# A change to a kernel

A Trainium2 kernel in Tile for eight cores. Each change is traced through the code before it is run; then its result is given, and at the end why.

## The inputs

From the reference program:

~~~python
kernel_name = 'mk_adaln_d2_jaxref_r8_2eeb36'
~~~

The reference program's inputs, by name, type and shape, before any split over the cores:

~~~text
L0_attn_x: bfloat16 [16, 512, 128]
L0_attn_Wq: bfloat16 [128, 512]
L0_attn_Wk: bfloat16 [128, 512]
L0_attn_Wv: bfloat16 [128, 512]
L0_attn_Wout: bfloat16 [512, 128]
L0_attn_bout: bfloat16 [128]
L0_ffn_w_gate: bfloat16 [128, 8]
L0_ffn_w_expert: bfloat16 [128, 128]
L0_ffn_b_expert: bfloat16 [128]
L0_c: bfloat16 [16, 128]
L0_wmod: bfloat16 [128, 768]
L1_attn_Wq: bfloat16 [128, 128]
L1_attn_Wk: bfloat16 [128, 128]
L1_attn_Wv: bfloat16 [128, 128]
L1_attn_bias_table: bfloat16 [255, 16]
L1_attn_ln_gamma: bfloat16 [128]
L1_attn_ln_beta: bfloat16 [128]
L1_ffn_w_router: bfloat16 [128, 8]
L1_ffn_w_gating: bfloat16 [128, 8]
L1_ffn_w_gate: bfloat16 [8, 128, 512]
L1_ffn_w_up: bfloat16 [8, 128, 512]
L1_ffn_w_down: bfloat16 [8, 512, 128]
L1_c: bfloat16 [16, 128]
L1_wmod: bfloat16 [128, 768]
~~~

## The kernel

This version passes the check below.

~~~python
import numpy as np
import ml_dtypes
import concourse.bass as bass
import concourse.tile as tile
from concourse import mybir
F32 = mybir.dt.float32
BF = mybir.dt.bfloat16
AF = mybir.ActivationFunctionType
OP = mybir.AluOpType
AX = mybir.AxisListType
GROUP = [list(range(8))]
FORCE = 0.0
def input_shard_spec():
    return {}
def _consts():
    ident = np.eye(128, dtype=np.float32)
    ustrict = np.triu(np.ones((128, 128), np.float32), 1)
    ones = np.ones((128, 128), np.float32)
    e0 = np.zeros((128, 128), np.float32)
    e0[0, :] = 1.0
    anti = ident[::-1].copy()
    return np.concatenate([ident, ustrict, ones, e0, anti], axis=1).astype(ml_dtypes.bfloat16)
def _consts32():
    out = np.zeros((128, 16), np.float32)
    for p in range(128):
        out[p, (p // 8) % 4] = 1.0
    out[:, 4:12] = 8.0 - np.arange(8)[None, :]
    out[:, 12:16] = -0.5
    return out
def cols(k):
    return slice(256 * (k // 2) + k % 2, 256 * (k // 2) + 256, 2)
def chain(*gens):
    for g in gens:
        yield from g
def merge(main, *sides, drain=True):
    live = [list(x) + [None] * (3 - len(x)) for x in sides]
    def turn():
        for x in list(live):
            for _ in range(x[1]):
                r = next(x[0], END)
                if r is END:
                    if x[2] is None:
                        live.remove(x)
                        break
                    x[0], x[2] = x[2], None
                elif r is IDLE and x[2] is not None:
                    if next(x[2], END) is END:
                        x[2] = None
    for _ in main:
        turn()
    while live and drain:
        turn()
IDLE, END = "idle", "end"
def slow(g):
    for _ in g:
        yield
        yield
def wait(n):
    for _ in range(n):
        yield IDLE
class Kern:
    safe = False
    def __init__(self, tc, ins, out):
        self.tc, self.nc, self.ins, self.out = tc, tc.nc, ins, out
    def sb(self, shape, dt, name, pool=None):
        return (pool or self.sp).tile(shape, dt, name=name)
    def tmp(self, shape, dt, tag, bufs=1):
        return self.wp.tile(shape, dt, name=tag, tag=tag, bufs=bufs)
    def dn(self, name):
        return name + "_safe" if self.safe else name
    def b4(self):
        return self.wp.tile([128, 2080], BF, name="b4", tag="b4", bufs=9)
    def mm(self, shape, dt=F32):
        return self.pp.tile(shape, dt, name="mm", tag="mm", bufs=2)
    def st(self, shape=(128, 2, 512), dt=F32):
        return self.pp.tile(list(shape), dt, name="st", tag="st", bufs=3)
    def dma(self, out, in_, eng=None):
        return (eng or self.nc.sync).dma_start(out=out, in_=in_)
    def setup(self):
        nc, ins, v, g = self.nc, self.ins, self.nc.vector, self.nc.gpsimd
        sb, dma = self.sb, self.dma
        self.mhalf = sb([128, 4], F32, "mhalf")
        g.memset(self.mhalf[:], -0.5)
        warm = self.b4()[:, 0:512]
        v.memset(warm, 0.0)
        wps = self.mm([128, 512])
        for _ in range(12):
            nc.tensor.matmul(wps[:], lhsT=warm[:, 0:128], rhs=warm, start=True, stop=True)
        nc.scalar.preload_act_table_set("exp_and_others")
        cw = nc.inline_tensor(_consts(), name=self.dn("cst_bf"))
        cst = sb([128, 640], BF, "cst")
        dma(cst[:], cw[:, :], nc.scalar)
        self.ident, self.ustrict, self.ones, self.e0, self.anti = (cst[:, i * 128:(i + 1) * 128] for i in range(5))
        self.wmod = [sb([128, 768], BF, f"wmod{l}") for l in range(2)]
        dma(self.wmod[0][:, 0:256], ins["L0_wmod"][:, 0:256], nc.scalar)
        pid = self.pid = nc.sync.partition_id()
        self.x0 = []
        def loadx(s):
            x0 = sb([128, 4, 128], BF, f"x0_{s}")
            src = ins["L0_attn_x"][:, :, :][bass.ds(pid + 8 * s, 1), :, :]
            dma(x0[:].rearrange("p (kk j) d -> p kk (j d)", j=2), src.rearrange("o (kk p j) d -> (o p) kk (j d)", kk=2, j=2))
            self.x0.append(x0)
        def load(name, shape, src, eng=None):
            t = sb(shape, BF, name)
            dma(t[:], src, eng)
            return t
        loadx(0)
        cc = sb([128, 4], BF, "cc")
        for l in range(2):
            src = ins[f"L{l}_c"][:, :].rearrange("(s r) d -> r d s", s=2)[bass.ds(pid, 1), :, :]
            dma(cc[:, 2 * l:2 * l + 2], src.rearrange("o d s -> (o d) s"))
        self.wq = load("wq", [128, 512], ins["L0_attn_Wq"][:, :], nc.scalar)
        self.wk = load("wk", [128, 512], ins["L0_attn_Wk"][:, :], nc.scalar)
        self.wv = load("wv", [128, 512], ins["L0_attn_Wv"][:, :])
        loadx(1)
        dma(self.wmod[0][:, 256:768], ins["L0_wmod"][:, 256:768])
        dma(self.wmod[1][:], ins["L1_wmod"][:, :])
        cw32 = nc.inline_tensor(_consts32(), name=self.dn("cst_f32"))
        c32 = sb([128, 16], F32, "c32")
        dma(c32[:], cw32[:, :])
        self.hmask = c32[:, 0:4]
        self.erank = c32[:, 4:12]
        rm = nc.inline_tensor(np.tril(np.ones((8, 8), np.float32), -1).reshape(8, 1, 8), name=self.dn("rmask_t"))
        self.rmask = sb([128, 8], F32, "rmask")
        dma(self.rmask[:], rm[:, :, :][bass.ds(pid, 1), :, :].rearrange("o a r -> (o a) r").to_broadcast([128, 8]))
        self.wout = load("wout", [128, 4, 128], ins["L0_attn_Wout"][:, :].rearrange("(c p) d -> p c d", p=128))
        self.wg0 = load("wg0", [128, 8], ins["L0_ffn_w_gate"][:, :])
        self.we0 = load("we0", [128, 128], ins["L0_ffn_w_expert"][:, :])
        def loadrow(name, n=128):
            t = sb([128, n], BF, name + "_r")
            dma(t[:], ins[name][:].unsqueeze(0).to_broadcast([128, n]))
            return t
        self.bout = loadrow("L0_attn_bout")
        self.be0 = loadrow("L0_ffn_b_expert")
        self.w1 = {n: load(f"w1{n}", [128, 128], ins[f"L1_attn_W{n}"][:, :]) for n in "qkv"}
        tab = self.tab = sb([128, 2, 16], BF, "tab")
        g.memset(tab[:], 0.0)
        bt = ins["L1_attn_bias_table"]
        dma(tab[:, 0, :], bt[0:128, :])
        dma(tab[0:127, 1, :], bt[128:255, :])
        self.gam = loadrow("L1_attn_ln_gamma")
        self.bet = loadrow("L1_attn_ln_beta")
        wr = sb([128, 16], BF, "wr")
        dma(wr[:, 0:8], ins["L1_ffn_w_router"][:, :])
        dma(wr[:, 8:16], ins["L1_ffn_w_gating"][:, :])
        self.wr = wr
        self.tbrow = sb([128, 16], BF, "tbrow")
        dma(self.tbrow[:], bt[254:255, :].to_broadcast([128, 16]))
        e1 = sb([128, 4], F32, "sc_e")
        nc.scalar.activation(e1[:], cc[:], AF.Exp, scale=-1.0)
        v.tensor_scalar(e1[:], e1[:], 1.0, None, OP.add)
        v.reciprocal(e1[:], e1[:])
        self.sc = sb([128, 4], BF, "sc")
        v.tensor_tensor(self.sc[:], cc[:], e1[:], OP.mult)
        self.modP = [sb([128, 6, 2], F32, f"modP{l}") for l in range(2)]
        self.modcols(0, 0, 2)
        self.vaug0 = []
        for s in range(2):
            t = self.b4()[:].rearrange("p (c h d) -> p c h d", c=4, h=8)
            g.memset(t[:, :, :, 64:65], 1.0)
            self.vaug0.append(t)
    def modcols(self, l, a, b):
        nc, v = self.nc, self.nc.vector
        ps = self.mm([128, 6, 2])
        for i in range(a, b):
            nc.tensor.matmul(ps[:, i, :], lhsT=self.wmod[l][:, i * 128:(i + 1) * 128], rhs=self.sc[:, 2 * l:2 * l + 2], start=True, stop=True)
        m = self.modP[l]
        v.tensor_copy(m[:, a:b, :], ps[:, a:b, :])
        for i in (1, 4):
            if a <= i < b:
                v.tensor_scalar(m[:, i, :], m[:, i, :], 1.0, None, OP.add)
    def gates(self, s):
        nc, v, g, sb, sc = self.nc, self.nc.vector, self.nc.gpsimd, self.sb, self.sc
        ps = self.mm([128, 3, 128])
        for i, (l, idx) in enumerate(((0, 2), (0, 5), (1, 2))):
            nc.tensor.matmul(ps[:, i, :], lhsT=sc[:, 2 * l + s:2 * l + s + 1].to_broadcast([128, 128]), rhs=self.wmod[l][:, idx * 128:(idx + 1) * 128], start=True, stop=True)
        raw = self.tmp([128, 3, 128], F32, "gBr")
        v.tensor_copy(raw[:], ps[:])
        yield
        gB = self.tmp([128, 3, 128], F32, "gB", 2)
        self.clamp(gB[:], raw[:], [128, 3, 128], "gBt")
        yield
        wo = sb([128, 4, 128], BF, f"woutG{s}")
        g.tensor_tensor(wo[:], self.wout[:], gB[:, 0, :].unsqueeze(1).to_broadcast([128, 4, 128]), OP.mult)
        b0 = self.tmp([128, 128], BF, "bias0")
        g.tensor_tensor(b0[:], self.bout[:], gB[:, 0, :], OP.mult)
        x0b = sb([128, 4, 128], F32, f"x0b{s}")
        g.tensor_tensor(x0b[:], self.x0[s][:], b0[:].unsqueeze(1).to_broadcast([128, 4, 128]), OP.add)
        yield
        we = sb([128, 128], BF, f"weG{s}")
        g.tensor_tensor(we[:], self.we0[:], gB[:, 1, :], OP.mult)
        b1 = sb([128, 128], BF, f"bias1{s}")
        g.tensor_tensor(b1[:], self.be0[:], gB[:, 1, :], OP.mult)
        yield
        gg = sb([128, 128], F32, f"gg{s}")
        g.tensor_tensor(gg[:], self.gam[:], gB[:, 2, :], OP.mult)
        gbt = sb([128, 128], F32, f"gbt{s}")
        g.tensor_tensor(gbt[:], self.bet[:], gB[:, 2, :], OP.mult)
        self.woutG.append(wo)
        self.x0b.append(x0b)
        self.weG.append(we)
        self.bias1.append(b1)
        self.gg.append(gg)
        self.gbeta.append(gbt)
        yield
    def setup2(self):
        self.woutG, self.weG, self.x0b, self.bias1, self.gg, self.gbeta = [], [], [], [], [], []
        self.modcols(0, 2, 6)
        yield
        yield from self.gates(0)
    def setup3(self):
        nc, ins, v, g = self.nc, self.ins, self.nc.vector, self.nc.gpsimd
        sb, dma, sc = self.sb, self.dma, self.sc
        self.modcols(1, 0, 6)
        yield
        self.vaug1, self.vb = [], []
        for s in range(2):
            t = sb([128, 4, 16, 32], BF, f"vaug1_{s}")
            g.memset(t[:], 0.0)
            g.memset(t[:, :, :, 8:9], 1.0)
            self.vaug1.append(t)
            t = sb([128, 2, 16, 32], BF, f"vb_{s}")
            g.memset(t[:], 0.0)
            self.vb.append(t)
        self.w1T = {}
        for n in "qkv":
            ps = self.mm([128, 128], BF)
            nc.tensor.transpose(ps[:], self.w1[n][:], self.ident)
            t = sb([128, 128], BF, f"w1T{n}")
            if n == "v":
                v.tensor_copy(t[:].rearrange("p (s b d) -> p s b d", s=4, b=4), ps[:].rearrange("p (b s d) -> p s b d", s=4, b=4))
            else:
                v.tensor_copy(t[:], ps[:])
            self.w1T[n] = t
            yield
        yield from self.gates(1)
        self.gbP = sb([128, 2], F32, "gbP")
        self.clamp(self.gbP[:], self.modP[1][:, 5, :], [128, 2], "gbPt")
        ps = self.mm([16, 2, 128], BF)
        for i in range(2):
            nc.tensor.transpose(ps[:, i, :], self.tab[:, i, :], self.ident)
        ext = sb([16, 512], BF, "ext")
        g.memset(ext[:], 0.0)
        t254 = sb([16, 1], F32, "t254")
        v.tensor_copy(t254[:], ps[:, 1, 126:127])
        v.tensor_scalar(ext[:, 0:255], ps[:].rearrange("h a b -> h (a b)")[:, 0:255], t254[:], None, OP.subtract)
        extd = nc.dram_tensor(self.dn("extd"), [16, 512], BF)
        dma(extd[:, :], ext[:])
        TB = sb([128, 16, 384], BF, "TB")
        ed = extd[:, :]
        dma(TB[:], bass.AP(ed.tensor, 0, [[1, 128], [512, 16], [1, 384]]))
        self.TB = TB
        t254p = sb([128, 4, 4, 8], BF, "t254p")
        g.tensor_copy(t254p[:], self.tbrow[:].rearrange("p (b s) -> p s b", s=4).unsqueeze(3).to_broadcast([128, 4, 4, 8]))
        self.t254p = t254p
        yield
    def clamp(self, out, in_, shape, name):
        v = self.nc.vector
        a = self.tmp(shape, F32, name + "a")
        b = self.tmp(shape, F32, name + "b")
        v.tensor_scalar(a[:], in_, 0.0, 2.0, OP.is_ge, OP.mult)
        v.scalar_tensor_tensor(b[:], in_, -1.0, in_, OP.mult, OP.max)
        v.tensor_scalar(b[:], b[:], 0.25, None, OP.max)
        v.scalar_tensor_tensor(out, a[:], -1.0, b[:], OP.add, OP.mult)
    def load_late(self, after):
        ins = self.ins
        E = mybir.EngineType
        for name, shape, src in (
            ("wg", [128, 8, 512], ins["L1_ffn_w_gate"][:, :, :].rearrange("e h f -> h e f")),
            ("wu", [128, 8, 512], ins["L1_ffn_w_up"][:, :, :].rearrange("e h f -> h e f")),
            ("wd", [128, 8, 4, 128], ins["L1_ffn_w_down"][:, :, :].rearrange("e (c p) h -> p e c h", p=128)),
        ):
            t = self.sb(shape, BF, name)
            d = self.dma(t[:], src)
            self.after(d, after)
            setattr(self, name, t)
    def after(self, a, b):
        self.tc.add_manual_dep(a.ins, b.ins.name, mybir.DependencyInfo(mybir.DependencyClass.NoSync, mybir.DependencyReason.DATA), reason="order")
    def stats(self, xt, mv, rs, z, name, first=None):
        nc, v, g = self.nc, self.nc.vector, self.nc.gpsimd
        st = self.sb([128, 2, 6], F32, f"{name}_st{z}")
        ks = slice(2 * z, 2 * z + 2)
        for k in range(2):
            i = v.bn_stats(st[:, k, :], xt[:, 2 * z + k, :])
            if first is not None:
                self.after(i, first)
        for k in range(2):
            v.bn_aggr(mv[:, 2 * z + k, :], st[:, k, :])
        g.tensor_scalar(rs[:, ks], mv[:, ks, 1], 1e-5, None, OP.add)
        g.tensor_tensor(rs[:, ks], rs[:, ks], self.mhalf[:, 0:2], OP.pow)
    def ln_mod_T(self, xt, l, s, which, name, first=None, lat=4, on_act=False):
        nc, v = self.nc, self.nc.vector
        mv = self.sb([128, 4, 2], F32, name + "_mv")
        rs = self.sb([128, 4], F32, name + "_rs")
        xn = self.tmp([128, 4, 128], BF, "xn", 2)
        for z in range(2):
            self.stats(xt, mv, rs, z, name, first)
            if lat:
                yield IDLE
        for k in range(4):
            v.tensor_scalar(xn[:, k, :], xt[:, k, :], mv[:, k, 0:1], rs[:, k:k + 1], OP.subtract, OP.mult)
        yield from wait(max(lat - 2, 0))
        hT = self.sb([128, 512], BF, name + "_hT")
        m = self.modP[l]
        sc, sh = m[:, 3 * which + 1, s:s + 1], m[:, 3 * which, s:s + 1]
        for kk in range(2):
            ps = self.mm([128, 2, 128], BF)
            for j in range(2):
                nc.tensor.transpose(ps[:, j, :], xn[:, 2 * kk + j, :], self.ident)
            o = hT[:, 256 * kk:256 * kk + 256].rearrange("d (p j) -> d j p", j=2)
            if on_act and kk == 1:
                nc.scalar.activation(o, ps[:], AF.Identity, bias=sh, scale=sc)
            else:
                v.tensor_scalar(o, ps[:], sc, sh, OP.mult, OP.add)
            yield
        return hT
    def l0_shift(self, qT, kT):
        return None
    def l1_shift(self, q1, km):
        return None
    def shift(self, out, neg, h, n):
        pass
    def l0_pre(self, s):
        nc, v = self.nc, self.nc.vector
        hT = yield from self.ln_mod_T(self.x0[s], 0, s, 0, f"l0a{s}", self.first_exp if s else None, 4 if s else 0)
        qT, kT = (self.b4()[:, 0:2048].rearrange("p (m t) -> p m t", m=4) for _ in range(2))
        self.q0[s], self.k0[s] = qT, kT
        def qk(m):
            for w, t in ((self.wq, qT), (self.wk, kT)):
                ps = self.mm([128, 512])
                nc.tensor.matmul(ps[:], lhsT=w[:, m * 128:(m + 1) * 128], rhs=hT[:], start=True, stop=True)
                if w is self.wk and (s == 0 or m == 0):
                    nc.scalar.copy(t[:, m, :], ps[:])
                else:
                    v.tensor_copy(t[:, m, :], ps[:])
                yield
        yield from qk(0)
        for c in range(4):
            ps = self.mm([128, 512])
            nc.tensor.matmul(ps[:], lhsT=hT[:, c * 128:(c + 1) * 128], rhs=self.wv[:], start=True, stop=True)
            v.tensor_copy(self.vaug0[s][:, c, :, 0:64], ps[:].rearrange("p (h d) -> p h d", h=8))
            yield
        self.rest[s] = chain(*(qk(m) for m in range(1, 4)))
        if s == 0:
            yield from self.rest[s]
    def l0_attn(self, s):
        nc, v = self.nc, self.nc.vector
        qT, kT, va = self.q0[s], self.k0[s], self.vaug0[s]
        rec = self.rec[:, s, 0:32].rearrange("p (h k) -> p h k", k=4)
        on = self.b4()[:, 0:2048].rearrange("p (k f) -> p k f", k=4)
        self.on[s] = on
        Ps, acc = {}, None
        shift = self.l0_shift(qT, kT)
        for i in range(18):
            if i < 16:
                m, c = i // 4, i % 4
                st = self.st()
                for a in range(2):
                    nc.tensor.matmul(st[:, a, :], lhsT=kT[64 * a:64 * a + 64, m, c * 128:(c + 1) * 128], rhs=qT[64 * a:64 * a + 64, m, :], start=True, stop=not self.safe)
                    self.shift(st[:, a, :], shift, 2 * m + a, 8)
                P = Ps[i] = self.wp.tile([128, 2, 512], BF, name="P", tag="P", bufs=7)
                e = nc.scalar.activation(P[:], st[:], AF.Exp, scale=0.125)
                if self.first_exp is None:
                    self.first_exp = e
            yield
            if i >= 2:
                m, c = (i - 2) // 4, (i - 2) % 4
                P = Ps.pop(i - 2)
                if c == 0:
                    acc = self.st()
                for a in range(2):
                    for k in range(4):
                        nc.tensor.matmul(acc[:, a, k * 65:k * 65 + 65], lhsT=P[:, a, cols(k)], rhs=va[:, c, 2 * m + a, :], start=(c == 0 and k == 0), stop=(c == 3), skip_group_check=True)
                if c == 3 and m == 3:
                    for a in range(2):
                        av = acc[:, a, 0:260].rearrange("p (k d) -> p k d", d=65)
                        v.reciprocal(rec[:, 6 + a, :], av[:, :, 64])
                        v.tensor_tensor(on[:, :, 384 + a * 64:448 + a * 64], av[:, :, 0:64], rec[:, 6 + a, :].unsqueeze(2).to_broadcast([128, 4, 64]), OP.mult)
                elif c == 3:
                    raw = self.tmp([128, 2, 4, 65], F32, "raw", 2)
                    v.tensor_copy(raw[:].rearrange("p a k d -> p a (k d)"), acc[:, :, 0:260])
                    v.reciprocal(rec[:, 2 * m:2 * m + 2, :], raw[:, :, :, 64])
                    g = nc.gpsimd
                    for a in range(2):
                        g.tensor_tensor(on[:, :, m * 128 + a * 64:m * 128 + a * 64 + 64], raw[:, a, :, 0:64], rec[:, 2 * m + a, :].unsqueeze(2).to_broadcast([128, 4, 64]), OP.mult)
            yield
    def l0_post(self, s):
        nc, v = self.nc, self.nc.vector
        on = self.on[s]
        oT = self.b4()[:, 0:2048].rearrange("p (m k t) -> p m k t", m=4, k=4)
        for m in range(4):
            if m == 3:
                yield from wait(3 - s)
            ps = self.mm([128, 4, 128], BF)
            for k in range(4):
                nc.tensor.transpose(ps[:, k, :], on[:, k, m * 128:(m + 1) * 128], self.ident)
            v.tensor_copy(oT[:, m, :, :], ps[:])
            if s or m == 1:
                yield
        x1 = self.x0b[s]
        for z in range(2):
            ps = self.mm([128, 2, 128])
            for k in range(2):
                for m in range(4):
                    nc.tensor.matmul(ps[:, k, :], lhsT=oT[:, m, 2 * z + k, :], rhs=self.woutG[s][:, m, :], start=(m == 0), stop=(m == 3))
            v.tensor_tensor(x1[:, 2 * z:2 * z + 2, :], ps[:], self.x0b[s][:, 2 * z:2 * z + 2, :], OP.add)
            if s and z == 0:
                yield
        self.x1[s] = x1
        yield
    def l0_route(self, s):
        nc, v, g = self.nc, self.nc.vector, self.nc.gpsimd
        hT = yield from self.ln_mod_T(self.x1[s], 0, s, 1, f"l0b{s}", None, 6 - s)
        self.h2T[s] = hT
        ps = self.mm([128, 4, 8])
        for k in range(4):
            nc.tensor.matmul(ps[:, k, :], lhsT=hT[:, cols(k)], rhs=self.wg0[:], start=True, stop=True)
        sb = lambda sh, dt, n: self.sb(sh, dt, f"{n}_{s}")
        bc = lambda t: t.unsqueeze(2).to_broadcast([128, 4, 8])
        mx = sb([128, 4], F32, "r_mx")
        v.tensor_reduce(mx[:], ps[:], AX.X, OP.max)
        lm = sb([128, 4, 8], F32, "r_lm")
        v.tensor_tensor(lm[:], ps[:], bc(mx[:]), OP.subtract)
        ex = sb([128, 4, 8], F32, "r_ex")
        nc.scalar.activation(ex[:], lm[:], AF.Exp)
        sc = sb([128, 4, 8], F32, "r_sc")
        v.scalar_tensor_tensor(sc[:], lm[:], 0.0, self.erank.unsqueeze(1).to_broadcast([128, 4, 8]), OP.is_ge, OP.mult)
        m2 = sb([128, 4], F32, "r_m2")
        v.tensor_reduce(m2[:], sc[:], AX.X, OP.max)
        mask = sb([128, 4, 8], BF, "r_mask")
        v.tensor_tensor(mask[:], sc[:], bc(m2[:]), OP.is_equal)
        yield from wait(2)
        pc = self.mm([128, 5, 8])
        for k in range(4):
            nc.tensor.matmul(pc[:, 4, :], lhsT=self.ones, rhs=mask[:, k, :], start=(k == 0), stop=(k == 3))
        cnt = sb([128, 8], F32, "r_cnt")
        v.tensor_copy(cnt[:], pc[:, 4, :])
        every = sb([128, 8, 8], F32, "r_every")
        with self.tc.collective(replica_groups=GROUP, shared_outs=[every[:]], sems=1) as cc:
            (recv,) = cc.sems
            inc = cc.remote_dma_broadcast_einops(every[:], cnt[:], remote_sem=recv, repeat="R p f -> S p R f")
            cc.wait_inc(recv, inc, acquire=[every[:]])
        pl = self.mm([128, 4, 8])
        for k in range(4):
            kk = 2 * (k // 2)
            nc.tensor.matmul(pl[:, kk:kk + 2, :], lhsT=self.ustrict, rhs=mask[:, k:k + 1, :].to_broadcast([128, 2, 8]), start=(k == 0), stop=False, skip_group_check=True)
        for k in range(2):
            nc.tensor.matmul(pl[:, 2:4, :], lhsT=self.ones, rhs=mask[:, k:k + 1, :].to_broadcast([128, 2, 8]), start=False, stop=False, skip_group_check=True)
            nc.tensor.matmul(pl[:, 2 * k + 1, :], lhsT=self.ident, rhs=mask[:, 2 * k, :], start=False, stop=(k == 1), skip_group_check=True)
        loc = sb([128, 4, 8], F32, "r_loc")
        v.tensor_copy(loc[:], pl[:])
        gate = sb([128, 4], F32, "r_gate")
        v.tensor_reduce(gate[:], ex[:], AX.X, OP.add)
        v.reciprocal(gate[:], gate[:])
        self.route[s] = (mask, gate, loc, every)
        yield
    def l0_ffn(self, s):
        nc, v, g = self.nc, self.nc.vector, self.nc.gpsimd
        mask, gate, loc, every = self.route[s]
        sb = lambda sh, dt, n: self.sb(sh, dt, f"{n}_{s}")
        part = sb([128, 8, 8], F32, "r_part")
        v.tensor_tensor(part[:], every[:], self.rmask[:].unsqueeze(2).to_broadcast([128, 8, 8]), OP.mult)
        if s == 0:
            self.every0 = every
        else:
            v.tensor_tensor(part[:], part[:], self.every0[:], OP.add)
        off = sb([128, 8], F32, "r_off")
        v.tensor_reduce(off[:], part[:].rearrange("p r e -> p e r"), AX.X, OP.add)
        yield from wait(3)
        v.tensor_tensor(loc[:], loc[:], off[:].unsqueeze(1).to_broadcast([128, 4, 8]), OP.add)
        kp = sb([128, 4, 8], F32, "r_kp")
        v.scalar_tensor_tensor(kp[:], loc[:], 99.5, mask[:], OP.is_lt, OP.mult)
        fac = sb([128, 4], F32, "r_fac")
        v.tensor_reduce(fac[:], kp[:], AX.X, OP.add)
        v.tensor_tensor(fac[:], fac[:], gate[:], OP.mult)
        ps = self.mm([128, 4, 128])
        for k in range(4):
            nc.tensor.matmul(ps[:, k, :], lhsT=self.h2T[s][:, cols(k)], rhs=self.weG[s][:], start=True, stop=False)
            nc.tensor.matmul(ps[:, k, :], lhsT=self.e0, rhs=self.bias1[s][:], start=False, stop=True)
        x2 = sb([128, 4, 128], F32, "x2")
        for k in range(4):
            v.scalar_tensor_tensor(x2[:, k, :], ps[:, k, :], fac[:, k:k + 1], self.x1[s][:, k, :], OP.mult, OP.add)
        self.x2[s] = x2
        yield
    def l1_pre(self, s):
        nc, v, g = self.nc, self.nc.vector, self.nc.gpsimd
        hT = yield from self.ln_mod_T(self.x2[s], 1, s, 0, f"l1a{s}", None, 5, s == 0)
        q1 = self.sb([128, 512], BF, f"q1_{s}")
        k1 = self.sb([128, 512], BF, f"k1_{s}")
        if s:
            yield
        km = self.b4()[:, 0:2048].rearrange("p (m t) -> p m t", m=4)
        ps = self.mm([128, 512])
        nc.tensor.matmul(ps[:], lhsT=self.w1T["q"][:], rhs=hT[:], start=True, stop=True)
        v.tensor_copy(q1[:], ps[:])
        if s:
            yield
        ps = self.mm([128, 512])
        nc.tensor.matmul(ps[:], lhsT=self.w1T["k"][:], rhs=hT[:], start=True, stop=True)
        if s == 0:
            nc.scalar.activation(km[:, 0, :], ps[:], AF.Copy, scale=self.hmask[:, 0:1])
        else:
            v.tensor_scalar(km[:, 0, :], ps[:], self.hmask[:, 0:1], None, OP.mult)
        v.tensor_copy(k1[:], ps[:])
        for i in range(1, 4):
            v.tensor_scalar(km[:, i, :], k1[:], self.hmask[:, i:i + 1], None, OP.mult)
        yield
        if s:
            yield
        ps = self.mm([128, 4, 128])
        for c in range(4):
            nc.tensor.matmul(ps[:, c, :], lhsT=hT[:, c * 128:(c + 1) * 128], rhs=self.w1T["v"][:], start=True, stop=True)
        va = self.vaug1[s]
        v.tensor_copy(va[:].rearrange("p c h d -> p (c h) d")[:, :, 0:8], ps[:].rearrange("p c (h d) -> p (c h) d", d=8))
        x2b = self.sb([128, 4, 128], F32, f"x2b_{s}")
        yield
        pr = self.mm([128, 2, 16, 8])
        for i in range(2):
            nc.tensor.matmul(pr[:, i], lhsT=self.anti, rhs=va[:, 2 + i, :, 0:8], start=True, stop=True)
        vb = self.vb[s]
        v.tensor_copy(vb[:].rearrange("p c h d -> p (c h) d")[:, :, 9:17], pr[:].rearrange("p c h d -> p (c h) d"))
        cbc = self.sb([128, 128], F32, f"cbc_{s}")
        self.l1[s] = (q1, km, va, vb, cbc, x2b)
    def l1_const(self, s):
        nc, v, g = self.nc, self.nc.vector, self.nc.gpsimd
        q1, km, va, vb, cbc, x2b = self.l1[s]
        v254 = self.tmp([128, 4, 128], BF, "v254")
        v.tensor_tensor(v254[:].rearrange("p c (h d) -> p c h d", d=8), va[:, :, :, 0:8], self.t254p[:].rearrange("p s b d -> p (s b) d").unsqueeze(1).to_broadcast([128, 4, 16, 8]), OP.mult)
        yield
        pb = self.mm([128, 128])
        for c in range(4):
            nc.tensor.matmul(pb[:], lhsT=self.ones, rhs=v254[:, c, :], start=(c == 0), stop=(c == 3))
        v.tensor_copy(cbc[:], pb[:])
        for k in range(4):
            g.tensor_tensor(x2b[:, k, :], self.x2[s][:, k, :], self.gbeta[s][:], OP.add)
        yield
    def l1_attn(self, s):
        nc, v, g = self.nc, self.nc.vector, self.nc.gpsimd
        q1, km, va, vb, cbc, x2b = self.l1[s]
        scale = 128 ** -0.5
        o1 = self.tmp([128, 4, 128], F32, "o1", 2)
        units = [(ss, c) for ss in range(4) for c in range(4)]
        rec = self.rec[:, s, 32:96].rearrange("p (z k h) -> p z k h", z=4, k=4)
        Ps, acc, late = {}, None, []
        shift = self.l1_shift(q1, km)
        def norm(ss, aT):
            ps = self.mm([128, 4, 4, 32], BF)
            for k in range(4):
                nc.tensor.transpose(ps[:, k].rearrange("p b d -> p (b d)"), aT[:, cols(k)], self.ident)
            v.reciprocal(rec[:, ss], ps[:, :, :, 8])
            os_ = o1[:, :, ss * 32:ss * 32 + 32]
            ov = os_.rearrange("p k (h d) -> p k h d", d=8)
            v.tensor_tensor(ov, ps[:, :, :, 0:8], rec[:, ss].unsqueeze(3).to_broadcast([128, 4, 4, 8]), OP.mult)
            v.tensor_tensor(ov, ps[:, :, :, 9:17], ov, OP.add)
            (v if ss == 3 else g).tensor_tensor(os_, os_, cbc[:, ss * 32:ss * 32 + 32].unsqueeze(1).to_broadcast([128, 4, 32]), OP.add)
        for i in range(17):
            if i < 16:
                ss, c = units[i]
                sts = [self.st() for _ in range(2)]
                for b in range(4):
                    nc.tensor.matmul(sts[b // 2][:, b % 2, :], lhsT=km[32 * b:32 * b + 32, ss, c * 128:(c + 1) * 128], rhs=q1[32 * b:32 * b + 32, :], start=True, stop=not self.safe)
                    self.shift(sts[b // 2][:, b % 2, :], shift, 4 * b + ss, 16)
                Ps[i] = []
                for bp in range(2):
                    P = self.wp.tile([128, 2, 512], BF, name="P", tag="P", bufs=7)
                    self.last_exp = nc.scalar.activation(P[:], sts[bp][:], AF.Exp, scale=scale)
                    Ps[i].append(P)
            yield
            if i >= 1:
                ss, c = units[i - 1]
                P2 = Ps.pop(i - 1)
                if c == 0:
                    acc = self.mm([128, 512])
                for b in range(4):
                    nc.tensor.matmul(acc[32 * b:32 * b + 32, :], lhsT=va[:, c, ss * 4 + b, :], rhs=P2[b // 2][:, b % 2, :], start=(c == 0), stop=False, skip_group_check=True, tile_position=(0, 32 * b))
                if c >= 2:
                    for b in range(4):
                        u0 = 128 * (3 - c)
                        nc.tensor.matmul(acc[32 * b:32 * b + 32, 0:256], lhsT=vb[:, c - 2, ss * 4 + b, :], rhs=self.TB[:, 4 * b + ss, u0:u0 + 256], start=False, stop=(c == 3), skip_group_check=True, tile_position=(0, 32 * b))
                if c == 2 and late:
                    norm(*late.pop())
                if c == 3:
                    aT = self.wp.tile([128, 512], BF, name="aT", tag="aT", bufs=2)
                    v.tensor_copy(aT[:], acc[:])
                    late.append((ss, aT))
            yield
        norm(*late.pop())
        self.o1[s] = o1
    def l1_post(self, s):
        nc, v, g = self.nc, self.nc.vector, self.nc.gpsimd
        x2b = self.l1[s][5]
        o1 = self.o1[s]
        mv = self.sb([128, 4, 2], F32, f"l1n{s}_mv")
        rs = self.sb([128, 4], F32, f"l1n{s}_rs")
        x3 = self.x3[s] = self.sb([128, 4, 128], F32, f"x3_{s}")
        for z in range(2):
            self.stats(o1, mv, rs, z, f"l1n{s}")
            yield IDLE
        perm = lambda t: t.rearrange("p (b s d) -> p s b d", b=4, s=4)
        nat = lambda t: t.rearrange("p (s b d) -> p s b d", b=4, s=4)
        for k in range(4):
            e = g if k % 2 else v
            v.tensor_scalar(o1[:, k, :], o1[:, k, :], mv[:, k, 0:1], rs[:, k:k + 1], OP.subtract, OP.mult)
            e.tensor_tensor(nat(o1[:, k, :]), nat(o1[:, k, :]), perm(self.gg[s][:]), OP.mult)
            e.tensor_tensor(perm(x3[:, k, :]), nat(o1[:, k, :]), perm(x2b[:, k, :]), OP.add)
            if k % 2:
                yield IDLE
        yield IDLE
    def ffn_pre(self, s):
        nc, v, g = self.nc, self.nc.vector, self.nc.gpsimd
        hT = yield from self.ln_mod_T(self.x3[s], 1, s, 1, f"l1b{s}", None, 5)
        sb = lambda sh, dt, n: self.sb(sh, dt, f"{n}_{s}")
        ps = self.mm([128, 4, 2, 8])
        for k in range(4):
            nc.tensor.matmul(ps[:, k].rearrange("p a e -> p (a e)"), lhsT=hT[:, cols(k)], rhs=self.wr[:], start=True, stop=True)
        mx = sb([128, 4, 2], F32, "f_mx")
        v.tensor_reduce(mx[:], ps[:], AX.X, OP.max)
        lm = sb([128, 4, 2, 8], F32, "f_lm")
        v.tensor_tensor(lm[:], ps[:], mx[:].unsqueeze(3).to_broadcast([128, 4, 2, 8]), OP.subtract)
        er = sb([128, 2, 4, 8], F32, "f_er")
        nc.scalar.activation(er[:, 0], lm[:, :, 0, :], AF.Exp)
        e = nc.scalar.activation(er[:, 1], lm[:, :, 1, :], AF.Exp, scale=10.0)
        self.last_sm = e
        sr = sb([128, 2, 4], F32, "f_sr")
        v.tensor_reduce(sr[:], er[:], AX.X, OP.add)
        p = sb([128, 4, 8], F32, "f_p")
        v.tensor_tensor(p[:], er[:, 0], er[:, 1], OP.mult)
        sp_ = sb([128, 4], F32, "f_sp")
        v.tensor_reduce(sp_[:], p[:], AX.X, OP.add)
        q = sb([128, 4], F32, "f_q")
        v.tensor_tensor(q[:], sr[:, 0], sr[:, 1], OP.mult)
        v.scalar_tensor_tensor(sp_[:], q[:], 1e-9, sp_[:], OP.mult, OP.add)
        v.reciprocal(sp_[:], sp_[:])
        cw = sb([128, 4, 8], BF, "f_cw")
        v.tensor_tensor(cw[:], p[:], sp_[:].unsqueeze(2).to_broadcast([128, 4, 8]), OP.mult)
        self.ffn_in[s] = (hT, xs := sb([128, 8, 512], BF, "f_xs"))
        yield from wait(2)
        self.xs_gen[s] = self.xs_make(s, cw, hT, xs)
    def xs_make(self, s, cw, hT, xs):
        nc, v = self.nc, self.nc.vector
        for e_ in range(8):
            ps = self.mm([128, 4, 128])
            for k in range(4):
                nc.tensor.matmul(ps[:, k, :], lhsT=cw[:, k, e_:e_ + 1].to_broadcast([128, 128]), rhs=self.ident, start=True, stop=True)
            o = xs[:, e_, :].rearrange("d (kk p j) -> d kk j p", kk=2, j=2)
            h = hT[:].rearrange("d (kk p j) -> d kk j p", kk=2, j=2)
            for kk in range(2):
                v.tensor_tensor(o[:, kk], ps[:, 2 * kk:2 * kk + 2, :], h[:, kk], OP.mult)
            self.nxs[s] = e_ + 1
            yield
            if s == 0:
                yield
    def u_pre(self, s):
        nc, v = self.nc, self.nc.vector
        hT, xs = self.ffn_in[s]
        for e in range(8):
            ut = self.b4()[:, 0:2048].rearrange("p (f t) -> p f t", f=4)
            for f in range(4):
                u = self.mm([128, 512])
                nc.tensor.matmul(u[:], lhsT=self.wu[:, e, f * 128:(f + 1) * 128], rhs=xs[:, e, :], start=True, stop=True)
                v.tensor_copy(ut[:, f, :], u[:])
                self.ut[s, e, f] = ut
                yield
                yield
    def out_part(self, s, kk, acc, n):
        nc, v = self.nc, self.nc.vector
        w = 256 * n
        fo = self.tmp([128, w], BF, f"fo{n}")
        v.tensor_scalar(fo[:], acc, self.gbP[:, s:s + 1], None, OP.mult)
        yield
        ps = self.mm([128, 2 * n, 128], BF)
        for k in range(2 * n):
            nc.tensor.transpose(ps[:, k, :], fo[:, cols(k)], self.ident)
        y = self.tmp([128, w], BF, f"y{n}")
        v.tensor_tensor(y[:].rearrange("p (k d) -> p k d", d=128), ps[:], self.x3[s][:, 2 * kk:2 * kk + 2 * n, :], OP.add)
        ev = self.tmp([128, 8, w], BF, "big" if n == 2 else "ev")
        with self.tc.collective(replica_groups=GROUP, shared_outs=[ev[:]], sems=1) as cc:
            (recv,) = cc.sems
            inc = cc.remote_dma_broadcast_einops(ev[:], y[:], remote_sem=recv, repeat="R p f -> S p R f")
            cc.wait_inc(recv, inc, acquire=[ev[:]])
        for z in range(2):
            for i in range(n):
                r = 256 * (kk + i)
                o = self.out[8 * s + 4 * z:8 * s + 4 * z + 4, r:r + 256, :].rearrange("r (p j) d -> p r (j d)", j=2)
                self.dma(o, ev[:, 4 * z:4 * z + 4, 256 * i:256 * i + 256], (nc.sync, nc.scalar)[z if kk == 1 else 0])
        yield
    def silu(self, sg, gp):
        i = self.nc.scalar.activation(sg[:], gp[:], AF.Silu)
        self.after(i, self.last_exp)
    def ffn(self, s):
        nc, v, g = self.nc, self.nc.vector, self.nc.gpsimd
        hT, xs = self.ffn_in[s]
        acc = self.st()
        hs, sgs = {}, {}
        steps = [(e, fp) for e in range(8) for fp in range(2)]
        def down(i):
            e, fp = steps[i]
            hh = hs.pop(i)
            for a in range(2):
                f = 2 * fp + a
                nc.tensor.matmul(acc[:, 0, :], lhsT=self.wd[:, e, f, :], rhs=hh[:, a, :], start=(e == 0 and f == 0), stop=(e == 7 and f == 3))
        def gate(i):
            e, fp = steps[i]
            gp = self.st()
            for a in range(2):
                f = 2 * fp + a
                nc.tensor.matmul(gp[:, a, :], lhsT=self.wg[:, e, f * 128:(f + 1) * 128], rhs=hT[:], start=True, stop=True)
            sgs[i] = self.wp.tile([128, 2, 512], BF, name="P", tag="P", bufs=7)
            self.silu(sgs[i], gp)
        gate(0)
        for i, (e, fp) in enumerate(steps):
            if i < 15:
                gate(i + 1)
            yield
            sg = sgs.pop(i)
            hs[i] = hh = self.wp.tile([128, 2, 512], BF, name="P", tag="P", bufs=7)
            if (s, e, 2 * fp + 1) in self.ut:
                v.tensor_tensor(hh[:], self.ut[s, e, 2 * fp][:, 2 * fp:2 * fp + 2, :], sg[:], OP.mult)
            else:
                for a in range(2):
                    f = 2 * fp + a
                    if (s, e, f) in self.ut:
                        v.tensor_tensor(hh[:, a, :], self.ut[s, e, f][:, f, :], sg[:, a, :], OP.mult)
                        continue
                    u = self.mm([128, 512])
                    nc.tensor.matmul(u[:], lhsT=self.wu[:, e, f * 128:(f + 1) * 128], rhs=xs[:, e, :], start=True, stop=True)
                    if a:
                        us = self.wp.tile([128, 512], BF, name="aT", tag="aT", bufs=2)
                        nc.scalar.copy(us[:], u[:])
                        u = us
                    v.tensor_tensor(hh[:, a, :], u[:], sg[:, a, :], OP.mult)
            if i >= 1:
                down(i - 1)
            yield
        down(15)
        yield
        self.fin[s] = self.out_part(s, 0, acc[:, 0, :], 2)
    def ffn_half(self, s, kk):
        nc, v = self.nc, self.nc.vector
        hT, xs = self.ffn_in[s]
        tk = slice(256 * kk, 256 * kk + 256)
        acc = self.st()
        hs = {}
        def down(e):
            for f in range(4):
                nc.tensor.matmul(acc[:, 0, 0:256], lhsT=self.wd[:, e, f, :], rhs=hs[e][:, f, :], start=(e == 0 and f == 0), stop=(e == 7 and f == 3))
        sgs = {}
        def gate(e):
            gp = self.st([128, 4, 256])
            for f in range(4):
                nc.tensor.matmul(gp[:, f, :], lhsT=self.wg[:, e, f * 128:(f + 1) * 128], rhs=hT[:, tk], start=True, stop=True)
            sgs[e] = self.wp.tile([128, 4, 256], BF, name="P", tag="P", bufs=7)
            self.silu(sgs[e], gp)
        gate(0)
        for e in range(8):
            if e < 7:
                gate(e + 1)
            hs[e] = hh = self.wp.tile([128, 4, 256], BF, name="P", tag="P", bufs=7)
            for a in range(2):
                u = self.mm([128, 2, 256])
                for f in range(2):
                    ff = 2 * a + f
                    nc.tensor.matmul(u[:, f, :], lhsT=self.wu[:, e, ff * 128:(ff + 1) * 128], rhs=xs[:, e, tk], start=True, stop=True)
                if a:
                    us = self.wp.tile([128, 2, 256], BF, name="aT", tag="aT", bufs=2)
                    nc.scalar.copy(us[:], u[:])
                    u = us
                v.tensor_tensor(hh[:, 2 * a:2 * a + 2, :], u[:], sgs[e][:, 2 * a:2 * a + 2, :], OP.mult)
                yield
            if e >= 1:
                down(e - 1)
        down(7)
        yield
        self.fin[s, kk] = self.out_part(s, kk, acc[:, 0, 0:256], 1)
    def verdict(self):
        nc, v = self.nc, self.nc.vector
        rec = self.rec[:].rearrange("p s n -> p (s n)")
        ok = self.tmp([128, 192], F32, "v_ok")
        v.tensor_scalar(ok[:], rec, 1e-30, None, OP.is_ge)
        v.scalar_tensor_tensor(ok[:], rec, 1e30, ok[:], OP.is_le, OP.mult)
        n = self.tmp([128, 1], F32, "v_n")
        v.tensor_reduce(n[:], ok[:], AX.X, OP.add)
        nb = self.tmp([128, 1], BF, "v_nb")
        v.tensor_scalar(nb[:], n[:], -1.0, 192.0, OP.mult, OP.add)
        yield from wait(2)
        ps = self.mm([128, 1])
        nc.tensor.matmul(ps[:], lhsT=self.ones, rhs=nb[:], start=True, stop=True)
        cnt = self.tmp([128, 1], F32, "v_cnt")
        v.tensor_copy(cnt[:], ps[:])
        every = self.tmp([128, 8, 1], F32, "v_every")
        with self.tc.collective(replica_groups=GROUP, shared_outs=[every[:]], sems=1) as cc:
            (recv,) = cc.sems
            inc = cc.remote_dma_broadcast_einops(every[:], cnt[:], remote_sem=recv, repeat="R p f -> S p R f")
            cc.wait_inc(recv, inc, acquire=[every[:]])
        tot = self.tmp([128, 1], F32, "v_tot")
        v.tensor_reduce(tot[:], every[:].rearrange("p r o -> p (r o)"), AX.X, OP.add)
        flag = self.sb([128, 1], mybir.dt.int32, "v_flag")
        v.tensor_scalar(flag[:], tot[:], FORCE, None, OP.add)
        yield from wait(2)
        self.flag = nc.values_load(flag[0:1, 0:1], min_val=0, max_val=1 << 20)
        yield
    def run(self):
        tc = self.tc
        with tc.sbuf_pool(name="sp", bufs=1) as self.sp, tc.sbuf_pool(name="wp", bufs=1) as self.wp, tc.psum_pool(name="pp", bufs=1) as self.pp:
            self.x1, self.x2, self.x3, self.h2T, self.route, self.l1, self.ffn_in, self.on, self.o1, self.q0, self.k0 = ({} for _ in range(11))
            self.rec = self.sb([128, 2, 96], F32, "rec")
            self.first_exp = None
            self.ut, self.fin, self.rest, self.xs_gen, self.nxs = {}, {}, {}, {}, {0: 0, 1: 0}
            with tc.manual_schedule(engines={mybir.EngineType.PE}):
                self.body()
    def body(self):
        tc = self.tc
        self.setup()
        pre = self.l0_pre(0)
        for _ in range(8):
            next(pre)
        merge(self.l0_attn(0), (chain(pre, self.l0_pre(1), self.setup2()), 1))
        self.load_late(self.first_exp)
        merge(self.l0_attn(1), (chain(self.l0_post(0), self.l0_route(0), self.l0_ffn(0), self.l1_pre(0)), 1, self.setup3()), (slow(self.rest[1]), 1))
        merge(self.l1_attn(0), (chain(self.l0_post(1), self.l0_route(1), self.l0_ffn(1), self.l1_pre(1)), 1, self.l1_const(0)))
        def up0():
            yield from self.xs_gen[0]
            yield from self.u_pre(0)
        merge(self.l1_attn(1), (chain(self.l1_post(0), self.ffn_pre(0), up0()), 1, self.l1_const(1)), drain=False)
        def pre1():
            yield from self.l1_post(1)
            yield from self.ffn_pre(1)
            yield from self.xs_gen[1]
        p1 = pre1()
        merge(self.ffn(0), (p1, 1), drain=False)
        while self.nxs[1] < 2:
            next(p1)
        merge(self.ffn_half(1, 0), (p1, 1), (self.fin[0], 1), (self.verdict(), 1))
        merge(self.ffn_half(1, 1), (self.fin[1, 0], 1))
        for _ in self.fin[1, 1]:
            pass
def drive(g):
    for _ in g:
        pass
class Safe(Kern):
    safe = True
    def neg(self, mx, n):
        nc, v = self.nc, self.nc.vector
        nm = self.tmp([128, 4, 16], BF, "s_nm")
        v.tensor_scalar(nm[:, :, 0:n], mx[:, :, 0:n], -1.0, None, OP.mult)
        ps = self.mm([16, 4, 128], BF)
        neg = self.b4()[0:16, 0:512]
        for k in range(4):
            nc.tensor.transpose(ps[0:n, k, :], nm[:, k, 0:n], self.ident)
            v.tensor_copy(neg[0:n, cols(k)], ps[0:n, k, :])
        return neg
    def l0_shift(self, qT, kT):
        nc, v = self.nc, self.nc.vector
        mx = self.tmp([128, 4, 16], F32, "s_mx")
        for h in range(8):
            m, a = h // 2, slice(64 * (h % 2), 64 * (h % 2) + 64)
            for k in range(4):
                ps = self.mm([128, 512])
                nc.tensor.matmul(ps[:], lhsT=qT[a, m, cols(k)], rhs=kT[a, m, :], start=True, stop=True)
                v.tensor_reduce(mx[:, k, h:h + 1], ps[:], AX.X, OP.max)
        return self.neg(mx, 8)
    def l1_shift(self, q1, km):
        nc, v = self.nc, self.nc.vector
        mx = self.tmp([128, 4, 16], F32, "s_mx")
        for h in range(16):
            b = slice(32 * (h // 4), 32 * (h // 4) + 32)
            for k in range(4):
                ps = self.mm([128, 512])
                nc.tensor.matmul(ps[:], lhsT=q1[b, cols(k)], rhs=km[b, h % 4, :], start=True, stop=True)
                v.tensor_reduce(mx[:, k, h:h + 1], ps[:], AX.X, OP.max)
        return self.neg(mx, 16)
    def shift(self, out, neg, h, n):
        self.nc.tensor.matmul(out, lhsT=self.ident[0:n, h:h + 1].to_broadcast([n, 128]), rhs=neg[0:n, :], start=False, stop=True)
    def body(self):
        self.setup()
        drive(self.setup2())
        for s in range(2):
            drive(self.l0_pre(s))
            if s:
                drive(self.rest[s])
            drive(self.l0_attn(s))
            if s == 0:
                self.load_late(self.first_exp)
                drive(self.setup3())
            for g in (self.l0_post(s), self.l0_route(s), self.l0_ffn(s), self.l1_pre(s), self.l1_const(s)):
                drive(g)
        for s in range(2):
            drive(self.l1_attn(s))
            drive(self.l1_post(s))
            drive(self.ffn_pre(s))
            drive(self.xs_gen[s])
        drive(self.ffn(0))
        drive(self.fin[0])
        for kk in range(2):
            drive(self.ffn_half(1, kk))
            drive(self.fin[1, kk])
def kernel(tc, ins, outs):
    k = Kern(tc, ins, outs[0])
    k.run()
    with tc.If(k.flag > 0):
        Safe(tc, ins, outs[0]).run()
~~~

## The check

Each version is built for the chip and then run in the instruction-level simulator with its race detector on. The run must end, and the outputs must be finite and agree with the reference within bounds. A version can fail by a data race, a semaphore race, a deadlock, NaN or inf, wrong values, a read of memory that it has not written, or a refusal by the build. The simulator fills memory that was never written with NaN and refuses most reads of bytes that still belong to an earlier tile. Tile gives a tile its slot at its first write; tiles of one tag take their slots in the order in which the code first writes them, while other ready work may be reordered; a deadlock over slots is found when the kernel is built. The race detector takes semaphore waits and drains, with what follows from them, as order. Queue order serves between TensorE's matmuls and transposes, except in the row-tile case below; on another engine it does not order a compute instruction's write after an earlier compute instruction's read, whatever the distance. It also counts as data races, when nothing orders them, two engines on one PSUM bank and 32-partition quadrant, reads included; two matmuls from different row tiles of one tiling mode into one bank and quadrant; and two Pool instructions in which different Q7 cores both read or both write the same 16 partitions, the cores being counted from each operand's start partition. A wait on an engine's compute instruction covers its earlier compute instructions. Most reads of SBUF or PSUM bytes last written under another tensor's name are refused, padding included.

## Change 1, to the kernel above

~~~diff
--- before.py
+++ after.py
@@ -9,7 +9,7 @@
 OP = mybir.AluOpType
 AX = mybir.AxisListType
 GROUP = [list(range(8))]
-FORCE = 0.0
+FORCE = 1.0
 def input_shard_spec():
     return {}
 def _consts():
~~~

### Trace

1. The diff has one hunk. `FORCE = 0.0` becomes `FORCE = 1.0`. The constant is read once, in `verdict`: `v.tensor_scalar(flag[:], tot[:], FORCE, None, OP.add)`. No tile, tag or shape changes. `flag` feeds `with tc.If(k.flag > 0)` around `Safe(tc, ins, outs[0]).run()`.

2. Value of the flag. `nb = 192 - n` is 0 where every reciprocal is in range, so `cnt` is 0 on each core and `tot` sums eight zeros. The flag was 0 and is now 1 as int32, inside `max_val=1 << 20`. Every core sums the same eight counts, so all eight enter the branch. The collectives in `Safe` therefore have all their peers, and no split of cores can hang them.

3. The branch was already built in the passing version, so space, operand rules and slot cycles were checked there. What is new is its execution. Could its DRAM names clash? `self.dn` appends `_safe` to the inline constants and `extd`. `out` is rewritten in full by the second `out_part` calls. This closes.

4. Does `Safe.body` read something not set? `rest[1]` is driven after `l0_pre(1)`. `setup3` runs before `l0_post(0)` and makes `w1T`, `vaug1`, `vb`, `TB` and `gates(1)`. `load_late` follows the first exp. `ffn(0)` finds `self.ut` empty and computes every `u`. `ffn_half` finds `xs_gen[1]` fully driven. Every read has its writer.

5. Values of the shift in layer 0. For h=0, k=0, `ps` is [128 tokens, 512 keys] and its max goes to `mx[:, 0, 0]`. Head 7 uses rows 64..127 and m=3. Only columns 0:8 of `mx` are written, and `neg` reads `0:n` with n=8. The transposes give `ps[0:8, k, :]`, which is copied to `neg[0:8, cols(k)]`; the four column sets cover 512. The added matmul has `lhsT=self.ident[0:n, h:h + 1]` broadcast to [8,128], so each output row receives `neg[h, t]`. Scores become s − max, correct up to bf16 rounding common to numerator and denominator.

6. Are the two matmuls in one layer-0 score bank ordered? The score matmul has K=64 at row 0 or 64, and the shift has K=8 at row 0, hence a 32-row tile. For a=1 the rows differ, but a 64-row and a 32-row tile are different tiling modes. The check counts different row tiles of one mode, so this place does not meet that condition.

7. The same question in layer 1. The score is `lhsT=km[32 * b:32 * b + 32, ss, c * 128:(c + 1) * 128]`, K=32, `start=True, stop=not self.safe`. The shift has n=16: `lhsT=self.ident[0:n, h:h + 1].to_broadcast([n, 128])`, at partitions 0..15. Both take a 32-row tile with 128 columns, which is one tiling mode. At i=0, b=0 both sit at row 0, and queue order holds. At b=1 the score is at row tile 32 and the shift at row tile 0, both writing `sts[0][:, 1, :]`, one 2 KiB bank, four quadrants. b=2 pairs row 64 with row 0 on `sts[1][:, 0, :]`, and b=3 pairs row 96 with row 0. The same holds at i=8 and i=15.

8. Does anything order that pair? They are adjacent in the loop, with no other engine between. The shift's rhs `neg` was ready before the loop, so it brings no wait on the score. The Trainium skill's PSUM page says different row tiles cannot access one bank at the same time and that software must synchronise them. Tile gives two TensorE instructions queue order only, which does not serve across row tiles. The suspicion stands.

9. The remaining row-tile use is `l1_shift`: each `ps` comes from `mm` with two slots, holds one matmul, and is reused only after VectorE has reduced it. That wait orders the row tiles.

10. The forecast rests on step 7: the forced branch brings score and shift from different row tiles into one bank without a wait, on every layer-1 unit with b above 0. Values and termination otherwise look sound. A data race is expected; the remaining doubt is whether the detector assigns the 16-row shift to the 32-row mode.

Verdict before the run: it fails with a data race (chance of passing: 22 in 100).

### Result

The version failed with a data race.

~~~text
concourse.bass_interp.WorkerRaceCondition: Worker process crashed during simulation: 1 (exit code 1), 2 (exit code 1), 3 (exit code 1), 4 (exit code 1), 5 (exit code 1), 6 (exit code 1), 7 (exit code 1), 8 (exit code 1)
Worker 1 raised bass_rust.PsumBankConflict: PSUM bank conflict (core 0): PE WRITE(st_4649) and the earlier PE WRITE(st_4649) both use PSUM bank 7, partitions 0-31, and nothing orders them: the earlier instruction is PE instruction #4028 and engine PE is only synchronized with PE instructions through #4022. PSUM collision: two Tensor Engine matmuls from different row tiles (stationary operands at SBUF partitions 32 and 0, tiling mode 32x128) write the same PSUM bank quadrant (partitions 0-127 and 0-127) without ordering. The PE array runs different row tiles of one tiling mode concurrently; on  [cut]
Prior Instruction I-4653 :  PE Matmult out=[dt.float32@st_4649_set+512:[[1024, 128], [1, 512]]] in=[dt.bfloat16@q1_0_3755_set+16384:[[512, 32], [1, 512]], dt.bfloat16@b4_3757_set+66560:[[2080, 32], [1, 128]]] start_tensor_calc=True stop_tensor_calc=False tile_size=(32, 128) tile_position=(32, 0) ldweights=False  layer=timed_kernel
Current Instruction I-4654 :  PE Matmult out=[dt.float32@st_4649_set+512:[[1024, 128], [1, 512]]] in=[dt.bfloat16@b4_4640_set:[[2080, 16], [1, 512]], dt.bfloat16@cst_2951_set+4:[[640, 16], [0, 128]]] start_tensor_calc=False stop_tensor_calc=True tile_size=(32, 128) tile_position=(0, 0) ldweights=False  update:S[PE_88]+=4 layer=timed_kernel
Prior Instruction Traceback:
File "kernel.py", line 901, in kernel
Safe(tc, ins, outs[0]).run()
File "kernel.py", line 810, in run
self.body()
File "kernel.py", line 888, in body
drive(self.l1_attn(s))
File "kernel.py", line 838
~~~

## Trying a fix

Steps 7 and 8 found it: the message's `km` score at row 32 and `cst` shift at row 0, both 32x128, write `st_4649+512` unordered. The repair needs `neg` copies at each score's row; `shift` then stays on that row tile. Layer 0 mixes modes and needs none.

~~~diff
--- before.py
+++ after.py
@@ -319,5 +319,5 @@
     def l1_shift(self, q1, km):
         return None
-    def shift(self, out, neg, h, n):
+    def shift(self, out, neg, h, n, r=0):
         pass
     def l0_pre(self, s):
@@ -560,5 +560,5 @@
                 for b in range(4):
                     nc.tensor.matmul(sts[b // 2][:, b % 2, :], lhsT=km[32 * b:32 * b + 32, ss, c * 128:(c + 1) * 128], rhs=q1[32 * b:32 * b + 32, :], start=True, stop=not self.safe)
-                    self.shift(sts[b // 2][:, b % 2, :], shift, 4 * b + ss, 16)
+                    self.shift(sts[b // 2][:, b % 2, :], shift, 4 * b + ss, 16, 32 * b)
                 Ps[i] = []
                 for bp in range(2):
@@ -842,11 +842,12 @@
     def neg(self, mx, n):
         nc, v = self.nc, self.nc.vector
-        nm = self.tmp([128, 4, 16], BF, "s_nm")
-        v.tensor_scalar(nm[:, :, 0:n], mx[:, :, 0:n], -1.0, None, OP.mult)
-        ps = self.mm([16, 4, 128], BF)
-        neg = self.b4()[0:16, 0:512]
-        for k in range(4):
-            nc.tensor.transpose(ps[0:n, k, :], nm[:, k, 0:n], self.ident)
-            v.tensor_copy(neg[0:n, cols(k)], ps[0:n, k, :])
+        nm = self.tmp([128, 4, 128], BF, "xn", 2)
+        for k in range(4):
+            v.tensor_scalar(nm[:, k, :].rearrange("p (r j) -> p r j", j=n), mx[:, k, 0:n].unsqueeze(1).to_broadcast([128, 128 // n, n]), -1.0, None, OP.mult)
+        ps = self.mm([128, 4, 128], BF)
+        neg = self.b4()[:, 0:512]
+        for k in range(4):
+            nc.tensor.transpose(ps[:, k, :], nm[:, k, :], self.ident)
+            v.tensor_copy(neg[:, cols(k)], ps[:, k, :])
         return neg
     def l0_shift(self, qT, kT):
@@ -870,6 +871,6 @@
                 v.tensor_reduce(mx[:, k, h:h + 1], ps[:], AX.X, OP.max)
         return self.neg(mx, 16)
-    def shift(self, out, neg, h, n):
-        self.nc.tensor.matmul(out, lhsT=self.ident[0:n, h:h + 1].to_broadcast([n, 128]), rhs=neg[0:n, :], start=False, stop=True)
+    def shift(self, out, neg, h, n, r=0):
+        self.nc.tensor.matmul(out, lhsT=self.ident[r:r + n, r + h:r + h + 1].to_broadcast([n, 128]), rhs=neg[r:r + n, :], start=False, stop=True)
     def body(self):
         self.setup()
~~~

Head h repeats every n rows, and 32*b is a multiple of n=16, so `ident[r:r + n, r + h:r + h + 1]` selects it. Score and shift then share row tile 32*b, where queue order serves. The wider `nm` borrows the equally shaped `xn` slots, so SBUF demand does not grow, and `mm` still fits one bank. The remaining risk is a second fault in the forced branch after layer-1 scores, which the stopped run never reached. Chance of passing: 80 in 100.

The patched version passed the check.

The run confirms that the forced branch now completes with score and shift on one row tile, and the check found no second fault behind the first; the patched version was not run on a chip. This cures the fault: queue order now serves, no wait is added, and `FORCE = 1.0` stays. That layer 0 needs no change is shown here for the check only.

## Why change 1 failed

The deciding rule, in the check and on the Trainium skill's PSUM page, is that different row tiles of one tiling mode may not write one bank and quadrant unordered; queue order is not enough. Before the change, `FORCE = 0.0` left the branch with these lines untaken.

A run on a chip would be harmed when the branch executes: that page measured error 1004 for such writes at four or more fp32 columns per matmul.

The trace in hindsight. The forecast was right, by the real cause; steps 7 and 8 decided it. One step is false. Step 9 says "The remaining row-tile use is `l1_shift`": `l0_shift` also uses row tiles, at rows 0 and 64. The protection step 9 describes covers it too, since each `ps` holds one matmul and is reduced before reuse.

The result settles step 10's doubt: the 16-row shift is given a 32-row tile. Layer 0's score and shift, weighed in step 6, brought no report in either run, and the patched version leaves their row tiles as they were. That fits different modes in the checker; whether the pair is safe on a chip is not settled.

To carry over. When a flag makes a fallback branch run for the first time, compare the start partitions and tile sizes of matmuls that write one PSUM bank and quadrant, whether or not they accumulate: different row tiles of one mode need an ordering beyond TensorE queue order.
